# A change to a kernel

A Trainium2 kernel in raw Bass. Each change is traced through the code before it is run; then its result is given, and at the end why.

## The inputs

From the reference program:

~~~python
kernel_name = 'mk_prb_d1_jaxref_r8_e2b032'
_drawn_inputs = setup_inputs
def setup_inputs(seed: int=0):
    np.random.seed(seed)
    _w = jnp.asarray
    def _L0_attn_setup():
        import jax, jax.numpy as jnp
        import numpy as np
        B, S, E, H, D = (4, 256, 128, 16, 64)
        def _large_negative_number(dtype):
            return jnp.asarray(-0.7 * jnp.finfo(dtype).max, dtype=dtype)
        key = jax.random.key(seed)
        k1, k2, k3 = jax.random.split(key, 3)
        x = jax.random.normal(k1, (B, S, E), dtype=jnp.float32)
        qkv_w = jax.random.normal(k2, (E, H, 3 * D), dtype=jnp.float32) * (1.0 / np.sqrt(E))
        qkv_b = jnp.zeros((H, 3 * D), dtype=jnp.float32)
        out_w = jax.random.normal(k3, (H, D, E), dtype=jnp.float32) * (1.0 / np.sqrt(H * D))
        out_b = jnp.zeros((E,), dtype=jnp.float32)
        return {'x': x, 'qkv_w': qkv_w, 'qkv_b': qkv_b, 'out_w': out_w, 'out_b': out_b}
    _L0_attn_in = _L0_attn_setup()
    def _L0_ffn_setup():
        import jax, jax.numpy as jnp
        import numpy as np
        DIM = 128
        def _reference_tuple_inner(x, W_r, W_k, W_v, mu_r, mu_k):
            B, T, C = x.shape
            x_prev = jnp.concatenate([jnp.zeros((B, 1, C), x.dtype), x[:, :-1, :]], axis=1)
            xr = mu_r * x + (1.0 - mu_r) * x_prev
            xk = mu_k * x + (1.0 - mu_k) * x_prev
            r = jax.nn.sigmoid(jnp.einsum('btc,dc->btd', xr, W_r))
            k = jnp.einsum('btc,dc->btd', xk, W_k)
            k_act = jnp.square(jax.nn.relu(k))
            out = r * jnp.einsum('btc,dc->btd', k_act, W_v)
            new_state = x[:, -1, :]
            return (out, new_state)
        key = jax.random.key(seed)
        ks = jax.random.split(key, 6)
        B, T, C = (8, 256, DIM)
        x = jax.random.normal(ks[0], (B, T, C), dtype=jnp.float32)
        s = 1.0 / np.sqrt(C)
        W_r = jax.random.uniform(ks[1], (C, C), jnp.float32, -s, s)
        W_k = jax.random.uniform(ks[2], (C, C), jnp.float32, -s, s)
        W_v = jax.random.uniform(ks[3], (C, C), jnp.float32, -s, s)
        mu_r = jax.random.uniform(ks[4], (C,), jnp.float32)
        mu_k = jax.random.uniform(ks[5], (C,), jnp.float32)
        return {'x': x, 'W_r': W_r, 'W_k': W_k, 'W_v': W_v, 'mu_r': mu_r, 'mu_k': mu_k}
    _L0_ffn_in = _L0_ffn_setup()
    _d = {'L0_attn_x': _L0_attn_in['x'], 'L0_attn_qkv_w': _L0_attn_in['qkv_w'], 'L0_attn_qkv_b': _L0_attn_in['qkv_b'], 'L0_attn_out_w': _L0_attn_in['out_w'], 'L0_attn_out_b': _L0_attn_in['out_b'], 'L0_ffn_W_r': _L0_ffn_in['W_r'], 'L0_ffn_W_k': _L0_ffn_in['W_k'], 'L0_ffn_W_v': _L0_ffn_in['W_v'], 'L0_ffn_mu_r': _L0_ffn_in['mu_r'], 'L0_ffn_mu_k': _L0_ffn_in['mu_k']}
    _x0 = _d['L0_attn_x']
    _d['L0_attn_x'] = jax.random.normal(jax.random.fold_in(jax.random.key(seed), 1), (16, 256, 128), dtype=_x0.dtype)
    del _x0
    return _d
def setup_inputs(seed=0):
    import zlib
    import numpy as np
    out = dict(_drawn_inputs(seed))
    spreads = {'L0_attn_qkv_b': (0.0, 0.1), 'L0_attn_out_b': (0.0, 0.1)}
    factors = {'L0_ffn_W_r': 3.264, 'L0_ffn_mu_r': 6.42}
    for name, (base, spread) in spreads.items():
        noise = np.random.default_rng([zlib.crc32(name.encode()), seed]).standard_normal(out[name].shape)
        drawn = base * np.exp(spread * noise) if base else spread * noise
        out[name] = jnp.asarray(drawn.astype(out[name].dtype))
    for name, factor in factors.items():
        out[name] = (out[name] * factor).astype(out[name].dtype)
    return out
~~~

## The kernel

This version passes the check below.

~~~python
from contextlib import ExitStack
import concourse.bass as bass
from concourse import mybir
ALU = mybir.AluOpType
ACT = mybir.ActivationFunctionType
F32 = mybir.dt.float32
F32R = mybir.dt.float32r
P = 128
BATCHES, TOKENS, E = 16, 256, 128
HEADS, D = 16, 64
PAIRS = HEADS // 2
QB = TOKENS // P
CAUSAL = P + TOKENS
EPS = 1e-5
MASKED = -0.7 * 3.4028234663852886e38
HIGHEST = 3.4e38
STEPS = 4
GROUP = HEADS // STEPS
GROUP_COLS = GROUP * D
PAIRS_PER = GROUP // 2
START, LAST = -4, 2 * STEPS - 1
JOBS = ((("qk", 2), ("qk", 3), ("v", 0), ("v", 1)),
        (("qk", 4), ("qk", 5), ("v", 2), ("mix_rk",)),
        (("qk", 6), ("qk", 7), ("v", 3), ("xT",)),
        (("qk", 0), ("qk", 1), ("mix_v",)))
AHEAD = {(2, "xT"), (3, "qk")}
KINDS = ("mix_rk", "mix_v", "qk", "v", "xT")
DVE_HEADS = (0, 2, 3)
ACT_HEADS = (1,)
DVE_NORMS = (0, 2)
POOL_NORMS = (1, 3)
HALVES = (slice(0, D), slice(D, P))
BLOCK_COLS = (slice(0, P), slice(P, CAUSAL))
CHUNKS = (slice(0, 4), slice(4, 8), slice(8, 16))
def chunk_of(head):
    return next(n for n, heads in enumerate(CHUNKS) if head < heads.stop)
class Step:
    def __init__(self, turn, c):
        self.turn, self.c = turn, c
        self.t = c % STEPS
    def back(self, n):
        return Step(self.turn, self.c - n)
    def number(self):
        return self.turn * STEPS + self.c if isinstance(self.turn, int) else None
    def batch(self, ahead=0):
        n = self.number()
        return n is None or 0 <= n // STEPS + ahead < BATCHES
    def count(self, per_batch, so_far):
        return self.turn * per_batch + (self.c // STEPS) * per_batch + so_far
    def heads(self, k):
        return self.count(HEADS, self.t * GROUP + k + 1)
    def groups(self):
        return self.count(STEPS, self.t + 1)
    def copies(self, k):
        of = DVE_HEADS if k in DVE_HEADS else ACT_HEADS
        return self.count(STEPS * len(of), self.t * len(of) + of.index(k) + 1)
    def norms(self, k):
        of = DVE_NORMS if k in DVE_NORMS else POOL_NORMS
        return self.count(STEPS * len(of), self.t * len(of) + of.index(k) + 1)
    def ahead(self, i):
        return int((self.t, JOBS[self.t][i][0]) in AHEAD)
    def has_job(self, i):
        return i < len(JOBS[self.t]) and self.batch(self.ahead(i))
    def job(self, i):
        kind, *what = JOBS[self.t][i]
        per, at = {"qk": PAIRS, "v": STEPS}.get(kind, 1), what[0] if what else 0
        return self.count(per, per * self.ahead(i) + at + 1)
    def job_before(self, i):
        if i >= 2:
            return self, i - 2
        s = self.back(1)
        return s, max(n for n in range(len(JOBS[s.t])) if n % 2 == i % 2)
def build(nc, x, xT, qkv_w, qkv_b, out_w, out_b, w_r, w_k, w_v, mu_r, mu_k, outT):
    with ExitStack() as ctx:
        def sb(name, shape, dt=F32):
            return ctx.enter_context(nc.sbuf_tensor(name, shape, dt))
        def bank(name):
            return ctx.enter_context(nc.psum_tensor(name, [P, 512], F32))
        def sem(name):
            return ctx.enter_context(nc.semaphore(name))
        wqkv = sb("wqkv", [E, HEADS, 3 * D])
        wq = [sb("wq_hi", [E, HEADS, D], F32R), sb("wq_lo", [E, HEADS, D], F32R)]
        wk = [sb("wk_hi", [E, HEADS, D], F32R), sb("wk_lo", [E, HEADS, D], F32R)]
        wv = [sb("wv_hi", [E, HEADS, D], F32R), sb("wv_lo", [E, HEADS, D], F32R)]
        bias = sb("bias", [P, 3, PAIRS])
        wo = sb("wo", [P, PAIRS, E])
        bo = sb("bo", [E, 1])
        bo_all = sb("bo_all", [E, 1])
        wr_sb, wk_sb, wv_sb = sb("mix_wr", [E, E]), sb("mix_wk", [E, E]), sb("mix_wv", [E, E])
        mu = sb("mu", [E, 2])
        ident = sb("ident", [P, P])
        mask = sb("mask", [P, CAUSAL])
        rsqrt_exp = sb("rsqrt_exp", [P, QB])
        eps = sb("eps", [P, QB])
        clear = sb("clear", [P, GROUP + 1])
        x_in = sb("x_in", [P, QB, E])
        stats = sb("stats", [P, QB, 6])
        mean_var = sb("mean_var", [P, QB, 2])
        var_eps = sb("var_eps", [P, QB])
        rstd = sb("rstd", [P, QB])
        centred = sb("centred", [P, QB, E])
        xn = sb("xn", [P, QB, E])
        xnT = sb("xnT", [E, 1 + TOKENS])
        xnT_hi, xnT_lo = sb("xnT_hi", [E, TOKENS], F32R), sb("xnT_lo", [E, TOKENS], F32R)
        qk = sb("qk", [P, PAIRS, 2 * TOKENS])
        v = sb("v", [P, QB, HEADS * D])
        x_res = sb("x_res", [E, TOKENS])
        x_step = sb("x_step", [E, TOKENS])
        x_mix = sb("x_mix", [E, 2, TOKENS])
        r_tanh = sb("r_tanh", [E, TOKENS])
        k_relu = sb("k_relu", [E, TOKENS])
        k_act = sb("k_act", [E, TOKENS])
        gated = sb("gated", [E, TOKENS])
        rest = sb("rest", [E, TOKENS])
        y = sb("y", [E, TOKENS])
        scores = sb("scores", [P, GROUP, CAUSAL])
        neg_top = sb("neg_top", [P, GROUP, QB])
        probs = sb("probs", [P, 2, GROUP, CAUSAL])
        total = sb("total", [P, GROUP, QB])
        inv_total = sb("inv_total", [P, GROUP, QB])
        probsT = sb("probsT", [P, 2, GROUP, CAUSAL])
        attnT = sb("attnT", [P, 2, PAIRS_PER, TOKENS])
        ps_head = [bank(f"ps_head{k}") for k in range(GROUP)]
        ps_attn = bank("ps_attn")
        ps_out = bank("ps_out")
        ps_side = [bank("ps_side0"), bank("ps_side1")]
        qkv_w_in = [sem(f"qkv_w_in{n}") for n in range(len(CHUNKS))]
        small_in = sem("small_in")
        weights_in = sem("weights_in")
        x_in_loaded = sem("x_in_loaded")
        x_res_loaded = sem("x_res_loaded")
        y_free = sem("y_free")
        mask_parts = sem("mask_parts")
        consts_ready = sem("consts_ready")
        hi_ready = sem("hi_ready")
        weights_split = sem("weights_split")
        v_bias_done = sem("v_bias_done")
        bo_done = sem("bo_done")
        stats_done = sem("stats_done")
        mean_done = sem("mean_done")
        var_done = sem("var_done")
        rstd_done = sem("rstd_done")
        centred_done = sem("centred_done")
        xn_done = sem("xn_done")
        xnT_done = sem("xnT_done")
        xnT_hi_done = sem("xnT_hi_done")
        xnT_split = sem("xnT_split")
        side_done = {k: sem(f"side_{k}_done") for k in KINDS}
        qk_ready = sem("qk_ready")
        v_ready = sem("v_ready")
        step_done = sem("step_done")
        mix_done = sem("mix_done")
        relu_done = sem("relu_done")
        k_act_done = sem("k_act_done")
        gated_done = sem("gated_done")
        residue_done = sem("residue_done")
        scores_done = sem("scores_done")
        masked_done = sem("masked_done")
        exp_done = sem("exp_done")
        inv_done = sem("inv_done")
        norm_dve = sem("norm_dve")
        norm_pool = sem("norm_pool")
        turned = sem("turned")
        probsT_dve = sem("probsT_dve")
        probsT_act = sem("probsT_act")
        pv_done = sem("pv_done")
        attnT_done = sem("attnT_done")
        out_done = sem("out_done")
        y_done = sem("y_done")
        side_free = {"xT": xnT_hi_done, "qk": qk_ready, "v": v_ready, "mix_rk": relu_done, "mix_v": gated_done}
        block = ctx.enter_context(nc.Block())
        SMALL_LOADS, WEIGHT_LOADS, CONSTS = 4, 4, 5
        def wait(eng, signal, n):
            if not isinstance(n, int) or n > 0:
                eng.wait_ge(signal, n)
        def copied(k):
            return probsT_dve if k in DVE_HEADS else probsT_act
        def run(eng, step_work):
            for c in range(START, STEPS):
                step_work(Step(0, c))
            with eng.Fori(1, BATCHES - 1) as turn:
                for c in range(STEPS):
                    step_work(Step(turn, c))
            for c in range(LAST + 1):
                step_work(Step(BATCHES - 1, c))
        def tokens(first):
            return slice(first, first + TOKENS) if isinstance(first, int) else bass.ds(first, TOKENS)
        def columns(s, ahead):
            return tokens((s.turn + (s.c // STEPS + ahead)) * TOKENS)
        def rows(s, ahead):
            first = s.turn * TOKENS + (s.c // STEPS + ahead) * TOKENS
            return x[tokens(first), :].rearrange("(b p) e -> p b e", p=P)
        @block.sync
        def _(sync):
            def load_weights():
                for n, heads in enumerate(CHUNKS):
                    sync.dma_start(wqkv[:, heads, :], qkv_w[:, heads, :]).then_inc(qkv_w_in[n], 16)
                sync.dma_start(wr_sb[:], w_r).then_inc(weights_in, 16)
                sync.dma_start(wk_sb[:], w_k).then_inc(weights_in, 16)
                sync.dma_start(wv_sb[:], w_v).then_inc(weights_in, 16)
                sync.dma_start(wo[:], out_w.rearrange("(c p) e -> p c e", p=P)).then_inc(weights_in, 16)
            def step_work(s):
                if s.t == 0 and s.batch(1):
                    wait(sync, xn_done, s.count(1, 1))
                    sync.dma_start(x_in[:], rows(s, 1)).then_inc(x_in_loaded, 16)
                if s.number() == START:
                    load_weights()
                if s.t == 3 and s.batch(-1):
                    wait(sync, y_done, s.count(1, 0))
                    sync.dma_start(outT[:, columns(s, -1)], y[:]).then_inc(y_free, 16)
                if s.t == 3 and s.batch():
                    sync.dma_start(x_res[:], xT[:, columns(s, 0)]).then_inc(x_res_loaded, 16)
            run(sync, step_work)
            sync.wait_ge(y_free, 16 * (BATCHES + 1))
        @block.gpsimd
        def _(pool):
            pool.memset(ident[:], 0.0).then_inc(mask_parts, 1)
            pool.memset(mask[:], 0.0).then_inc(mask_parts, 1)
            pool.memset(xnT[:, 0:1], 0.0).then_inc(mask_parts, 1)
            pool.memset(y[:], 0.0).then_inc(y_free, 16)
            pool.memset(rsqrt_exp[:], -0.5).then_inc(consts_ready, 1)
            pool.memset(eps[:], EPS).then_inc(consts_ready, 1)
            pool.wait_ge(mask_parts, 3)
            pool.affine_select(out=ident[:], in_=ident[:], compare_op=ALU.not_equal, fill=1.0, base=0,
                               pattern=[[-1, P]], channel_multiplier=1).then_inc(consts_ready, 1)
            for diagonal in (slice(0, P), slice(CAUSAL - P, CAUSAL)):
                pool.affine_select(out=mask[:, diagonal], in_=mask[:, diagonal], compare_op=ALU.is_ge,
                                   fill=MASKED, base=0, pattern=[[-1, P]],
                                   channel_multiplier=1).then_inc(consts_ready, 1)
            pool.wait_ge(consts_ready, CONSTS)
            def norm_head(s, k):
                if s.batch():
                    wait(pool, inv_done, s.heads(k))
                    for b, cols in enumerate(BLOCK_COLS):
                        block_probs = probs[:, s.t % 2, k, cols]
                        width = cols.stop - cols.start
                        last = pool.tensor_tensor(block_probs, block_probs,
                                                  inv_total[:, k, b:b + 1].to_broadcast([P, width]), ALU.mult)
                    last.then_inc(norm_pool, 1)
            def step_work(s):
                norm_head(s.back(1), 3)
                if s.t == 1 and s.batch(1):
                    wait(pool, mean_done, s.count(1, 2))
                    pool.tensor_tensor(var_eps[:], mean_var[:, :, 1], eps[:], ALU.add).then_inc(var_done, 1)
                    wait(pool, var_done, s.count(1, 2))
                    wait(pool, xn_done, s.count(1, 1))
                    pool.tensor_tensor(rstd[:], var_eps[:], rsqrt_exp[:], ALU.pow).then_inc(rstd_done, 1)
                    wait(pool, side_done["xT"], s.count(1, 1))
                    pool.tensor_tensor(centred[:], x_in[:], mean_var[:, :, 0:1].to_broadcast([P, QB, E]),
                                       ALU.subtract).then_inc(centred_done, 1)
                    wait(pool, rstd_done, s.count(1, 2))
                    wait(pool, centred_done, s.count(1, 2))
                    pool.tensor_tensor(xn[:], centred[:], rstd[:, :, None].to_broadcast([P, QB, E]),
                                       ALU.mult).then_inc(xn_done, 1)
                if s.t == 2 and s.batch():
                    wait(pool, relu_done, s.count(1, 1))
                    pool.tensor_tensor(k_act[:], k_relu[:], k_relu[:], ALU.mult).then_inc(k_act_done, 1)
                if s.t == 3 and s.batch(1):
                    wait(pool, xnT_done, s.count(1, 2))
                    wait(pool, mix_done, s.count(1, 1))
                    pool.tensor_tensor(x_step[:], xnT[:, 1:], xnT[:, 0:TOKENS],
                                       ALU.subtract).then_inc(step_done, 1)
                norm_head(s, 1)
            run(pool, step_work)
        @block.tensor
        def _(pe):
            pe.wait_ge(consts_ready, CONSTS)
            def split_product(out, weights, acts):
                parts = ((0, 0), (0, 1), (1, 0))
                for n, (a, b) in enumerate(parts):
                    mm = pe.matmul(out, weights[a], acts[b], start=(n == 0), stop=(n == len(parts) - 1))
                return mm
            def side_work(s, i):
                if not s.has_job(i):
                    return
                kind, *what = JOBS[s.t][i]
                out = ps_side[i % 2]
                last, n = s.job_before(i)
                if last.has_job(n):
                    wait(pe, side_free[JOBS[last.t][n][0]], last.job(n))
                if kind == "xT":
                    wait(pe, xn_done, s.job(i))
                    for b in range(QB):
                        mm = pe.transpose(out[:, b * P:(b + 1) * P], xn[:, b, :], ident[:])
                elif kind == "qk":
                    if s.number() is not None and s.number() < STEPS:
                        pe.wait_ge(weights_split, 3 * chunk_of(2 * what[0]) + 2)
                    wait(pe, xnT_split, s.count(1, 1 + s.ahead(i)))
                    pair = slice(2 * what[0], 2 * what[0] + 2)
                    acts = (xnT_hi[:], xnT_lo[:])
                    split_product(out[:, 0:TOKENS], [w[:, pair, :] for w in wq], acts)
                    mm = split_product(out[:, TOKENS:2 * TOKENS], [w[:, pair, :] for w in wk], acts)
                elif kind == "v":
                    group = what[0]
                    if s.number() is not None and s.number() < STEPS:
                        pe.wait_ge(weights_split, 3 * chunk_of((group + 1) * GROUP - 1) + 3)
                    wait(pe, xnT_split, s.count(1, 1))
                    heads = slice(group * GROUP, (group + 1) * GROUP)
                    for b in range(QB):
                        block_tokens = slice(b * P, (b + 1) * P)
                        mm = split_product(out[:, b * GROUP_COLS:(b + 1) * GROUP_COLS],
                                           (xnT_hi[:, block_tokens], xnT_lo[:, block_tokens]),
                                           [w[:, heads, :] for w in wv])
                elif kind == "mix_rk":
                    wait(pe, mix_done, s.count(1, 1))
                    if s.number() is not None and s.number() < STEPS:
                        pe.wait_ge(weights_in, 16 * WEIGHT_LOADS)
                    pe.matmul(out[:, 0:TOKENS], wr_sb[:], x_mix[:, 0, :], start=True, stop=True)
                    mm = pe.matmul(out[:, TOKENS:2 * TOKENS], wk_sb[:], x_mix[:, 1, :], start=True, stop=True)
                elif kind == "mix_v":
                    wait(pe, k_act_done, s.count(1, 1))
                    mm = pe.matmul(out[:, 0:TOKENS], wv_sb[:], k_act[:], start=True, stop=True)
                mm.then_inc(side_done[kind], 1)
            def score_pair(s, j):
                pair = PAIRS_PER * s.t + j
                wait(pe, qk_ready, s.count(PAIRS, pair + 1))
                before = s.back(2)
                for k in (2 * j, 2 * j + 1):
                    wait(pe, copied(k), before.copies(k))
                    if not before.batch():
                        wait(pe, masked_done, s.back(1).heads(k))
                for b, cols in ((1, BLOCK_COLS[1]), (0, BLOCK_COLS[0])):
                    for n, at in enumerate(HALVES):
                        mm = pe.matmul(ps_head[2 * j + n][:, cols], qk[at, pair, b * P:(b + 1) * P],
                                       qk[at, pair, TOKENS:TOKENS + (b + 1) * P], start=True, stop=True)
                mm.then_inc(scores_done, 1)
            def turn_head(s, k):
                u = s.back(1)
                if u.batch():
                    wait(pe, norm_dve if k in DVE_NORMS else norm_pool, u.norms(k))
                    if s.batch():
                        wait(pe, masked_done, s.heads(k))
                    else:
                        wait(pe, copied(k), s.back(2).copies(k))
                    for n in range(CAUSAL // P):
                        cols = slice(n * P, (n + 1) * P)
                        mm = pe.transpose(ps_head[k][:, cols], probs[:, u.t % 2, k, cols], ident[:])
                    mm.then_inc(turned, 1)
            def out_work(s):
                u = s.back(3)
                if u.batch():
                    wait(pe, attnT_done, u.groups())
                    if u.t == 0:
                        wait(pe, y_done, u.count(1, 0))
                        if u.number() == 0:
                            pe.wait_ge(bo_done, 1)
                    for j in range(PAIRS_PER):
                        mm = pe.matmul(ps_out[:, 0:TOKENS], wo[:, PAIRS_PER * u.t + j, :], attnT[:, u.t % 2, j, :],
                                       start=(u.t == 0 and j == 0), stop=(u.t == STEPS - 1 and j == PAIRS_PER - 1))
                    if u.t == STEPS - 1:
                        mm.then_inc(out_done, 1)
            def pv_work(s):
                u = s.back(2)
                if u.batch():
                    for k in (DVE_HEADS[-1], ACT_HEADS[-1]):
                        wait(pe, copied(k), u.copies(k))
                    wait(pe, v_ready, u.groups())
                    wait(pe, attnT_done, u.back(1).groups())
                    for j in range(PAIRS_PER):
                        first = j * TOKENS
                        for b, (queries, cols) in enumerate(((slice(first, first + TOKENS), slice(0, TOKENS)),
                                                             (slice(first + P, first + TOKENS), slice(TOKENS, CAUSAL)))):
                            for n, at in enumerate(HALVES):
                                h = GROUP * u.t + 2 * j + n
                                mm = pe.matmul(ps_attn[at, queries], v[:, b, h * D:(h + 1) * D],
                                               probsT[:, u.t % 2, 2 * j + n, cols], start=(b == 0), stop=(b == QB - 1))
                    mm.then_inc(pv_done, 1)
            def step_work(s):
                if s.batch():
                    for j in range(PAIRS_PER):
                        score_pair(s, j)
                side_work(s, 0)
                side_work(s, 1)
                turn_head(s, 0)
                turn_head(s, 1)
                side_work(s, 2)
                turn_head(s, 2)
                turn_head(s, 3)
                side_work(s, 3)
                if s.number() == 1:
                    pe.wait_ge(weights_in, 16 * WEIGHT_LOADS)
                    pe.wait_ge(small_in, 16 * SMALL_LOADS)
                    for p in range(PAIRS):
                        mm = pe.matmul(ps_out[:, 0:1], wo[:, p, :], bias[:, 2, p:p + 1],
                                       start=(p == 0), stop=(p == PAIRS - 1))
                    mm.then_inc(v_bias_done, 1)
                out_work(s)
                pv_work(s)
            run(pe, step_work)
        @block.scalar
        def _(act):
            act.dma_start(bias[:], qkv_b).then_inc(small_in, 16)
            act.dma_start(mu[:, 0:1], mu_r).then_inc(small_in, 16)
            act.dma_start(mu[:, 1:2], mu_k).then_inc(small_in, 16)
            act.dma_start(bo[:], out_b).then_inc(small_in, 16)
            def upper_weights(c):
                heads = CHUNKS[c]
                act.wait_ge(qkv_w_in[c], 16)
                for n, w in enumerate((wq, wk, wv)):
                    act.copy(w[0][:, heads, :], wqkv[:, heads, n * D:(n + 1) * D]).then_inc(hi_ready, 1)
            def side_work(s, i):
                if not s.has_job(i):
                    return
                kind, *what = JOBS[s.t][i]
                out = ps_side[i % 2]
                wait(act, side_done[kind], s.job(i)) if kind != "mix_v" else None
                if kind == "qk":
                    p = what[0]
                    for n, cols in enumerate((slice(0, TOKENS), slice(TOKENS, 2 * TOKENS))):
                        last = act.activation(qk[:, p, cols], out[:, cols], ACT.Identity, bias=bias[:, n, p:p + 1])
                    last.then_inc(qk_ready, 1)
                elif kind == "v":
                    group = what[0]
                    wait(act, pv_done, s.count(STEPS, group + 1 - STEPS))
                    act.copy(v[:, :, group * GROUP_COLS:(group + 1) * GROUP_COLS],
                             out[:].rearrange("p (b c) -> p b c", b=QB)).then_inc(v_ready, 1)
                elif kind == "xT":
                    wait(act, mix_done, s.count(1, 1))
                    wait(act, xnT_split, s.count(1, 1))
                    if s.number() is not None and s.number() < 0:
                        act.wait_ge(mask_parts, 3)
                    act.copy(xnT[:, 1:], out[:, 0:TOKENS]).then_inc(xnT_done, 1)
                    act.copy(xnT_hi[:], out[:, 0:TOKENS]).then_inc(xnT_hi_done, 1)
                elif kind == "mix_rk":
                    wait(act, gated_done, s.count(1, 0))
                    act.activation(r_tanh[:], out[:, 0:TOKENS], ACT.Tanh, scale=0.5)
                    act.activation(k_relu[:], out[:, TOKENS:2 * TOKENS],
                                   ACT.Relu).then_inc(relu_done, 1)
            def exp_head(s, k):
                if s.batch():
                    wait(act, masked_done, s.heads(k))
                    wait(act, turned, s.back(2).heads(k))
                    for b, cols in enumerate(BLOCK_COLS):
                        last = act.activation(probs[:, s.t % 2, k, cols], scores[:, k, cols], ACT.Exp,
                                              bias=neg_top[:, k, b:b + 1], scale=-1.0,
                                              accum_out=total[:, k, b:b + 1])
                    last.then_inc(exp_done, 1)
            def copy_head(s, k):
                u = s.back(1)
                if u.batch():
                    wait(act, turned, u.heads(k))
                    wait(act, pv_done, u.back(2).groups())
                    act.copy(probsT[:, u.t % 2, k, :], ps_head[k][:, 0:CAUSAL]).then_inc(probsT_act, 1)
            def step_work(s):
                u = s.back(3)
                if u.batch():
                    wait(act, pv_done, u.groups())
                    act.copy(attnT[:, u.t % 2, :, :], ps_attn[:]).then_inc(attnT_done, 1)
                exp_head(s, 0)
                side_work(s, 0)
                exp_head(s, 1)
                side_work(s, 1)
                exp_head(s, 2)
                copy_head(s, 1)
                side_work(s, 2)
                exp_head(s, 3)
                side_work(s, 3)
                if s.number() == START:
                    upper_weights(0)
                    upper_weights(1)
                    act.wait_ge(small_in, 16 * SMALL_LOADS)
                if s.number() == -1:
                    upper_weights(2)
            run(act, step_work)
        @block.vector
        def _(dve):
            def lower_weights(c):
                heads = CHUNKS[c]
                for n, w in enumerate((wq, wk, wv)):
                    dve.wait_ge(hi_ready, 3 * c + n + 1)
                    dve.tensor_tensor(w[1][:, heads, :], wqkv[:, heads, n * D:(n + 1) * D],
                                      w[0][:, heads, :].bitcast(F32), ALU.subtract).then_inc(weights_split, 1)
            def top_head(s, k):
                if s.batch():
                    if k % 2 == 0:
                        wait(dve, scores_done, s.count(PAIRS, PAIRS_PER * s.t + k // 2 + 1))
                    wait(dve, exp_done, s.back(1).heads(k))
                    dve.memset(clear[:, k:k + 1], 0.0)
                    for b, cols in enumerate(BLOCK_COLS):
                        last = dve.tensor_tensor_reduce(scores[:, k, cols], ps_head[k][:, cols],
                                                        mask[:, cols], -D ** -0.5, HIGHEST, ALU.add, ALU.min,
                                                        neg_top[:, k, b:b + 1])
                    last.then_inc(masked_done, 1)
            def invert_head(s, k):
                if s.batch():
                    wait(dve, exp_done, s.heads(k))
                    if k in POOL_NORMS:
                        wait(dve, norm_pool, s.back(1).norms(k))
                    dve.reciprocal(inv_total[:, k, :], total[:, k, :]).then_inc(inv_done, 1)
            def norm_head(s, k):
                if s.batch():
                    wait(dve, inv_done, s.heads(k))
                    for b, cols in enumerate(BLOCK_COLS):
                        block_probs = probs[:, s.t % 2, k, cols]
                        last = dve.tensor_scalar(block_probs, block_probs, inv_total[:, k, b:b + 1], None,
                                                 ALU.mult)
                    last.then_inc(norm_dve, 1)
            def copy_head(s, k):
                u = s.back(1)
                if u.batch():
                    wait(dve, turned, u.heads(k))
                    wait(dve, pv_done, u.back(2).groups())
                    dve.tensor_copy(probsT[:, u.t % 2, k, :], ps_head[k][:, 0:CAUSAL]).then_inc(probsT_dve, 1)
            def mix_work(s):
                if s.t == 0 and s.batch(-1):
                    wait(dve, gated_done, s.count(1, 0))
                    wait(dve, x_res_loaded, s.count(16, 0))
                    dve.scalar_tensor_tensor(out=rest[:], in0=gated[:], scalar=0.5, in1=x_res[:],
                                             op0=ALU.mult, op1=ALU.add).then_inc(residue_done, 1)
                if s.t == 0 and s.batch():
                    wait(dve, step_done, s.count(1, 1))
                    wait(dve, side_done["mix_rk"], s.count(1, 0))
                    for n in range(2):
                        last = dve.scalar_tensor_tensor(out=x_mix[:, n, :], in0=x_step[:], scalar=mu[:, n:n + 1],
                                                        in1=xnT[:, 0:TOKENS], op0=ALU.mult, op1=ALU.add)
                    last.then_inc(mix_done, 1)
                if s.t == 1 and s.batch(1):
                    wait(dve, x_in_loaded, s.count(16, 32))
                    for b in range(QB):
                        last = dve.bn_stats(stats[:, b, :], x_in[:, b, :])
                    last.then_inc(stats_done, 1)
                    wait(dve, stats_done, s.count(1, 2))
                    wait(dve, xn_done, s.count(1, 1))
                    dve.memset(clear[:, GROUP:GROUP + 1], 0.0)
                    for b in range(QB):
                        last = dve.bn_aggr(mean_var[:, b, :], stats[:, b, :])
                    last.then_inc(mean_done, 1)
                if s.t == 3 and s.batch(-1):
                    wait(dve, out_done, s.count(1, 0))
                    wait(dve, residue_done, s.count(1, 0))
                    wait(dve, y_free, s.count(16, 0))
                    dve.scalar_tensor_tensor(out=y[:], in0=ps_out[:, 0:TOKENS], scalar=bo_all[:, 0:1],
                                             in1=rest[:], op0=ALU.add, op1=ALU.add).then_inc(y_done, 1)
            def late_work(s):
                if s.t == 2 and s.batch(1):
                    wait(dve, xnT_hi_done, s.count(1, 2))
                    dve.tensor_tensor(xnT_lo[:], xnT[:, 1:], xnT_hi[:].bitcast(F32),
                                      ALU.subtract).then_inc(xnT_split, 1)
                if s.t == 3 and s.batch():
                    wait(dve, side_done["mix_v"], s.count(1, 1))
                    wait(dve, residue_done, s.count(1, 0))
                    dve.scalar_tensor_tensor(out=gated[:], in0=r_tanh[:], scalar=1.0, in1=ps_side[0][:, 0:TOKENS],
                                             op0=ALU.add, op1=ALU.mult).then_inc(gated_done, 1)
            def step_work(s):
                u = s.back(1)
                top_head(s, 0)
                invert_head(u, 3)
                top_head(s, 1)
                top_head(s, 2)
                top_head(s, 3)
                mix_work(s)
                invert_head(s, 0)
                copy_head(s, 0)
                norm_head(s, 0)
                invert_head(s, 1)
                copy_head(s, 2)
                copy_head(s, 3)
                invert_head(s, 2)
                late_work(s)
                norm_head(s, 2)
                if s.number() == -3:
                    lower_weights(0)
                if s.number() == -2:
                    lower_weights(1)
                    dve.wait_ge(small_in, 16 * SMALL_LOADS)
                    dve.wait_ge(consts_ready, CONSTS)
                if s.number() == 0:
                    lower_weights(2)
                if s.number() == 1:
                    dve.wait_ge(v_bias_done, 1)
                    dve.tensor_tensor(bo_all[:], ps_out[:, 0:1], bo[:], ALU.add).then_inc(bo_done, 1)
            run(dve, step_work)
def kernel(L0_attn_x, L0_attn_qkv_w, L0_attn_qkv_b, L0_attn_out_w, L0_attn_out_b,
           L0_ffn_W_r, L0_ffn_W_k, L0_ffn_W_v, L0_ffn_mu_r, L0_ffn_mu_k):
    import numpy as np
    from concourse import bacc
    from concourse.bass_utils import run_bass_kernel_spmd
    flat = np.asarray(L0_attn_x).reshape(BATCHES * TOKENS, E)
    by_pair = np.asarray(L0_attn_qkv_b).reshape(PAIRS, 2, 3, D).transpose(1, 3, 2, 0).reshape(P, 3, PAIRS)
    arrays = {
        "x": flat, "xT": flat.T, "qkv_w": L0_attn_qkv_w, "qkv_b": by_pair,
        "out_w": np.asarray(L0_attn_out_w).reshape(HEADS * D, E), "out_b": np.asarray(L0_attn_out_b).reshape(E, 1),
        "w_r": np.asarray(L0_ffn_W_r).T, "w_k": np.asarray(L0_ffn_W_k).T, "w_v": np.asarray(L0_ffn_W_v).T,
        "mu_r": np.asarray(L0_ffn_mu_r).reshape(E, 1), "mu_k": np.asarray(L0_ffn_mu_k).reshape(E, 1),
    }
    arrays = {name: np.ascontiguousarray(a) for name, a in arrays.items()}
    nc = bacc.Bacc("TRN2", target_bir_lowering=False, num_devices=1)
    args = [nc.dram_tensor(name, a.shape, F32, kind="ExternalInput").ap() for name, a in arrays.items()]
    outT = nc.dram_tensor("outT", (E, BATCHES * TOKENS), F32, kind="ExternalOutput").ap()
    build(nc, *args, outT)
    r = run_bass_kernel_spmd(nc, [arrays], core_ids=[0])
    return np.ascontiguousarray(r.results[0]["outT"].T).reshape(BATCHES, TOKENS, E)
~~~

## The check

Each version is built for the chip and then run in the instruction-level simulator with its race detector on. The run must end, and the outputs must be finite and agree with the reference within bounds. A version can fail by a data race, a semaphore race, a deadlock, NaN or inf, wrong values, a read of memory that it has not written, or a refusal by the build. The simulator fills memory that was never written with NaN and refuses most reads of bytes that still belong to an earlier tile.

## Change 1, to the kernel above

~~~diff
--- before.py
+++ after.py
@@ -18,7 +18,7 @@
 GROUP = HEADS // STEPS
 GROUP_COLS = GROUP * D
 PAIRS_PER = GROUP // 2
-START, LAST = -4, 2 * STEPS - 1
+START, LAST = -4, 2 * STEPS - 2
 JOBS = ((("qk", 2), ("qk", 3), ("v", 0), ("v", 1)),
         (("qk", 4), ("qk", 5), ("v", 2), ("mix_rk",)),
         (("qk", 6), ("qk", 7), ("v", 3), ("xT",)),
@@ -205,10 +205,10 @@
                     sync.dma_start(x_in[:], rows(s, 1)).then_inc(x_in_loaded, 16)
                 if s.number() == START:
                     load_weights()
-                if s.t == 3 and s.batch(-1):
+                if s.t == 2 and s.batch(-1):
                     wait(sync, y_done, s.count(1, 0))
                     sync.dma_start(outT[:, columns(s, -1)], y[:]).then_inc(y_free, 16)
-                if s.t == 3 and s.batch():
+                if s.t == 2 and s.batch():
                     sync.dma_start(x_res[:], xT[:, columns(s, 0)]).then_inc(x_res_loaded, 16)
             run(sync, step_work)
             sync.wait_ge(y_free, 16 * (BATCHES + 1))
@@ -337,7 +337,7 @@
                         mm = pe.transpose(ps_head[k][:, cols], probs[:, u.t % 2, k, cols], ident[:])
                     mm.then_inc(turned, 1)
             def out_work(s):
-                u = s.back(3)
+                u = s.back(2)
                 if u.batch():
                     wait(pe, attnT_done, u.groups())
                     if u.t == 0:
@@ -369,6 +369,7 @@
                 if s.batch():
                     for j in range(PAIRS_PER):
                         score_pair(s, j)
+                pv_work(s)
                 side_work(s, 0)
                 side_work(s, 1)
                 turn_head(s, 0)
@@ -385,7 +386,6 @@
                                        start=(p == 0), stop=(p == PAIRS - 1))
                     mm.then_inc(v_bias_done, 1)
                 out_work(s)
-                pv_work(s)
             run(pe, step_work)
         @block.scalar
         def _(act):
@@ -435,6 +435,11 @@
                                               bias=neg_top[:, k, b:b + 1], scale=-1.0,
                                               accum_out=total[:, k, b:b + 1])
                     last.then_inc(exp_done, 1)
+            def attn_out(s):
+                u = s.back(2)
+                if u.batch():
+                    wait(act, pv_done, u.groups())
+                    act.copy(attnT[:, u.t % 2, :, :], ps_attn[:]).then_inc(attnT_done, 1)
             def copy_head(s, k):
                 u = s.back(1)
                 if u.batch():
@@ -442,18 +447,15 @@
                     wait(act, pv_done, u.back(2).groups())
                     act.copy(probsT[:, u.t % 2, k, :], ps_head[k][:, 0:CAUSAL]).then_inc(probsT_act, 1)
             def step_work(s):
-                u = s.back(3)
-                if u.batch():
-                    wait(act, pv_done, u.groups())
-                    act.copy(attnT[:, u.t % 2, :, :], ps_attn[:]).then_inc(attnT_done, 1)
                 exp_head(s, 0)
+                exp_head(s, 1)
+                attn_out(s)
                 side_work(s, 0)
-                exp_head(s, 1)
+                exp_head(s, 2)
                 side_work(s, 1)
-                exp_head(s, 2)
                 copy_head(s, 1)
+                exp_head(s, 3)
                 side_work(s, 2)
-                exp_head(s, 3)
                 side_work(s, 3)
                 if s.number() == START:
                     upper_weights(0)
@@ -525,7 +527,7 @@
                     for b in range(QB):
                         last = dve.bn_aggr(mean_var[:, b, :], stats[:, b, :])
                     last.then_inc(mean_done, 1)
-                if s.t == 3 and s.batch(-1):
+                if s.t == 2 and s.batch(-1):
                     wait(dve, out_done, s.count(1, 0))
                     wait(dve, residue_done, s.count(1, 0))
                     wait(dve, y_free, s.count(16, 0))
~~~

### Trace

1. The diff, hunk by hunk.
 - `LAST` goes from 7 to 6, so the final turn runs c = 0..6.
 - Sync: the `outT` store and the `x_res` load move from t == 3 to t == 2 (`y`, `x_res`, `y_done`, `y_free`, `x_res_loaded`).
 - PE `out_work`: `u = s.back(2)` in place of `back(3)` (`ps_out`, `attnT`, `attnT_done`, `out_done`).
 - PE: `pv_work` moves from the end of the step to just after the scores (`ps_attn`, `probsT`, `v`).
 - ACT: the `attnT` copy becomes `attn_out` with `u = s.back(2)`, placed after two exps. exp, side and copy work are interleaved differently.
 - DVE: the `y` write moves from t == 3 to t == 2.
 No shapes or allocations change.

2. Does the shorter final turn lose work? Batch 15's last group is at turn 15, c=3 (number 63). Its transposes and copies run at c=4, and its `pv_work`, `attn_out` and `out_work` all use back(2) at c=5, where `u.t` is 3 and `out_done` is incremented. The `y` write is at c=6: number 66, 66//4 = 16, `batch(-1)` gives 15, which is valid. The store is also at c=6, writing columns (15+1-1)*256. `rest` for batch 15 runs at c=4, and pool's `norm_head(s.back(1), 3)` at c=4. Nothing is left for c=7.

3. `y` counts. With b = number//4, `y` at t=2 of batch b waits `out_done` ≥ b, `residue_done` ≥ b and `y_free` ≥ 16b.
 - b=1: the memset gave 16, and out group 3 of batch 0 (number 3) is issued by PE at number 5, which is t=1 of batch 1. DVE reaches `y` at number 6.
 - b=8: 16 + 7*16 = 128 = 16*8.
 - b=16: 16 + 15*16 = 256.
 The final wait of 16*17 is reached after the sixteenth store. The store waits `y_done` ≥ b, the write of this same batch. These counts meet exactly.

4. Could the earlier `x_res` load overwrite bytes that `rest` still reads? The load at t=2 of batch b replaces batch b-1's data, which `rest` reads at t=0 of batch b. In the same sync step, `wait(sync, y_done, s.count(1, 0))` comes first, and DVE's `y` waits `residue_done` ≥ b, which `rest` increments. The chain orders read before load. For b=0 (number 2) nothing was read earlier. The reader waits `x_res_loaded` ≥ 16b: one load per batch from batch 0, so 16 at b=1 and 256 at b=16. Each load is waited for before the next is issued, so no two share the count in flight.

5. `ps_out`. Group u.t=0 of batch b now starts at t=2 of batch b, the same step in which DVE drains batch b-1. Can PE's `start` matmul collide with that read? `wait(pe, y_done, u.count(1, 0))` asks for b increments, and the b-th is the drain itself. DVE reaches it after `top_head(s, 0..3)`, which need the scores PE issued earlier in step s and the exps of s-1, and after `out_done` from t=1. So there is neither overlap nor cycle.
 The bias product also uses `ps_out`, at number 1. The first `out_work` is now at number 2 with u.number() == 0, which waits `bo_done`; DVE increments that at the end of number 1. At number 1, `u` is -1 and does nothing. `bo_all` is read at number 6 behind `out_done`, itself behind `bo_done`.

6. `pv_work` near the front of step s, u = s-2. It waits `copied(3)` and `copied(1)` for u: DVE and ACT `copy_head` in step s-1, with DVE's count of head 3 covering heads 0 and 2. It waits `attnT_done` for s-3, incremented by `attn_out(s-1)`, so `ps_attn` is drained before it is rewritten.
 `v_ready`: group 0 is needed at t=2 and made at t=0; group 1 at t=3, made at t=0; group 2 at the next t=0, made at t=1; group 3 at the next t=1, made at t=2. Overwrites: `v` group 3 at t=2 of the next batch waits the pv count 4b+0, and that pv was at t=1. Group 2 at t=1 waits a pv from t=0. All are earlier in order.
 `probsT` parity: step s copies write (s-1)%2 after `pv_done` for s-3, while pv(s) reads (s-2)%2. They are disjoint slots.

7. `attnT` slot reuse. `attn_out(s)` writes slot (s-2)%2, last read by `out_work(s-2)`, whose u was s-4. It waits `pv_done` for s-2, from pv(s), issued after `out_work(s-1)`. The Trainium skill's TensorE page states that matmuls start and complete in program order, so the reading matmuls are over. `out_work(s)` waits `attnT_done` for s-2, from `attn_out(s)` in the same step. This is the tightest new handoff.

8. Is there a cycle in the new ACT order: exp0, exp1, attn_out, side0, exp2, side1, copy1, exp3, side2, side3? PE order is scores, pv, side0, side1, turn0, turn1, side2, turn2, turn3, side3, out.
 - attn_out(s) needs pv(s), which needs scores(s), step s-1 copies, and `v_ready` and `attnT_done` from earlier steps.
 - exp0 to exp3 need `masked_done` from DVE `top_head(s, k)`, which needs scores(s) and the exps of s-1, not any side job of s.
 - PE side2 needs ACT side0, and side3 needs ACT side1; ACT reaches both without waiting on PE side2 or a later PE item.
 - copy1 needs turn1(s), before side2 on PE; turn1 needs norms of s-1 and `masked_done(s, 1)`.
 - exp3 follows copy1, as it did before. DVE `invert_head(s, 3)` is in step s+1, and turn3(s) needs s-1's norm and `masked_done(s, 3)`.
 - DVE at t=2: `late_work` needs ACT side3, thus PE side3, thus turn3(s), which needs pool's `norm_head(s-1, 3)`, unlocked by DVE early in step s. The `y` wait is earlier and depends on t=1 PE work.
 - Pool at t=1 waits `mean_done`, produced by DVE in that step without pool's later items.
 No loop of waits appears. At a prologue step such as c=-1, all new pieces have `u.batch()` false.

9. Moved DVE neighbours: `y` at t=2 reads `rest` behind `residue_done`, and `rest` is rewritten at t=0 of the next batch, after `gated_done` from t=3. That `gated` write follows `y` on DVE's strict FIFO and waits on PE work issued later, so the old read is long past. Side banks: PE's release waits through `side_free` still name the increments ACT makes, and per-kind order on ACT is unchanged.
 Accumulation in `ps_attn` keeps its inner order (b then half, per j), and `ps_out` is a bank of its own with no other start between u.t 0 and 3.

10. Weighing: no fault found. The forecast is a pass, since the pipeline is shortened by one step consistently in LAST, sync, PE, ACT and DVE. The riskiest new access is PE's first `ps_out` matmul in the same step as DVE's `y` read; `wait(pe, y_done, u.count(1, 0))` closes it. The remaining doubt is a wait cycle among the reordered ACT items.

Verdict before the run: it passes the check (chance of passing: 92 in 100).

### Result

The version failed with a data race.

~~~text
PsumBankConflict: PSUM bank conflict (core 0): PE WRITE(ps_side0) and the earlier Activation READ(ps_side0) both use PSUM bank 6, partitions 0-31, and nothing orders them: the earlier instruction is Activation instruction #1024 and engine PE is only synchronized with Activation instructions through #1023.
Prior Instruction I-1749 : ACT TensorCopy wait:S[pv_done]>=60 out=[dt.float32@v_set+768:[[2048, 128], [1024, 2], [1, 256]]] in=[dt.float32@ps_side0_set:[[512, 128], [1, 512]]]  update:S[v_ready]++1
Current Instruction I-1231 :  PE Matmult wait:S[k_act_done]>=16 out=[dt.float32@ps_side0_set:[[512, 128], [1, 256]]] in=[dt.float32@k_act_set:[[256, 128], [1, 256]], dt.float32@mix_wv_set:[[128, 128], [1, 128]]] start_tensor_calc=True stop_tensor_calc=True tile_size=(128, 128) tile_position=(0, 0)  update:S[side_mix_v_done]++1
~~~

## Trying a fix

PE's `mix_v` matmul (`k_act_done`>=16, number 63, `i` = 2) writes `ps_side0`; ACT's earlier copy of `v` group 3 (`pv_done`>=60, number 62) reads it. `job_before(2)` names `("qk", 0)`, absent in batch 15 because it runs ahead, so PE skips the release wait. Before the change, `turn_head(s, 1)` covered this: `masked_done` follows DVE's `invert_head(u, 3)`, which waits for `exp_head(62, 3)`, and that stood after `side_work(s, 2)`. Moving `exp_head(s, 3)` ahead removes the cover, which fits PE knowing ACT only through #1023, not #1024. A repair must wait for the bank's last existing job. Searching back in PE's `side_work` does this for every skipped job, including number 0, and keeps the new ACT order.

~~~diff
--- before.py
+++ after.py
@@ -277,4 +277,6 @@
                 out = ps_side[i % 2]
                 last, n = s.job_before(i)
+                while not last.has_job(n) and last.c > START:
+                    last, n = last.job_before(n)
                 if last.has_job(n):
                     wait(pe, side_free[JOBS[last.t][n][0]], last.job(n))
~~~

At number 63 the search passes the absent `qk` and reaches `v` group 3, giving `v_ready` >= 15*4+4 = 64, incremented by that ACT copy. The copy needs only PE work issued earlier, so no cycle arises. At number 0 it adds `qk_ready` >= 1, already required by `score_pair`. `START` bounds the search; symbolic steps find their job at once. The main risk is another order, in the drain, that rested on the old ACT sequence; recounting found none. Chance of passing: 90 in 100.

The patched version passed the check.

The run confirms that waiting for the bank's last existing job closes the race; the patched version was not run on a chip. The patch cures the fault and gives up nothing of the change, as the only other wait it adds, at number 0, is redundant. "A repair must wait for the bank's last existing job" is too strong: putting `side_work(s, 2)` back before `exp_head(s, 3)` would also order the read, at the cost of that part of the change.

## Why change 1 failed

The rule comes from the code and the message: a writer of a PSUM bank and quadrant needs an ordering after another engine's last reader of that bank and quadrant. Before the change only ACT's order of work, passed on through DVE, gave the last batch that ordering.

A chip is exposed too: the Trainium skill's PSUM page says that TensorE writing and ScalarE reading one bank and quadrant together raises `PSUM_COLLISION` and corrupts reads. Whether they overlap was not run.

The trace in hindsight. Step 9 went wrong: "PE's release waits through `side_free` still name the increments ACT makes, and per-kind order on ACT is unchanged." It assumed that every side job issues a release wait. Running `job_before` and `has_job` for number 63 would have shown that `mix_v` issues none in the failing version.

Step 8 examined the reordered ACT list only for cycles. Its "PE side2 needs ACT side0" is false at number 63, where job 0 does not exist. It also noted "exp3 follows copy1, as it did before", which is true, but did not ask what the swap of exp3 and side2 unordered.

Step 2 traced the last batch's tail for `LAST`, attention, `y` and `rest`, but not its side jobs. Step 10's pass therefore does not follow; its named riskiest access, `ps_out`, is indeed closed by `y_done`.

To carry over. When one engine's work is reordered, recheck each handoff of a bank or buffer whose explicit wait is conditional or missing, especially in the last batch where look-ahead jobs vanish: the old order may have been the only thing protecting it.
